# Macaron block: half feed-forward, causal attention, half feed-forward with residual adds

A Trainium2 kernel in raw Bass, and a series of changes to it. Each change is traced through the code, then its result is given.

The kernel prepares the weights as fp16 high and low parts, then runs `PHASES`: a feed-forward pass over tile pairs, causal attention per batch, and a second feed-forward pass. The residual stream stays in `x_sb`, and the working buffers are slices of `arena`. The Vector engine takes normalisation statistics, block maxima, rounding steps and residual adds; Pool computes `rstd` by `pow` and the block scales; ScalarE does Silu, Exp, Abs and copies; TensorE does transposes and products into PSUM. Each engine has its own instruction stream, and counting semaphores such as `x_bn`, `x_stat`, `x_ve`, `z_bn` and `z_ru` order the hand-overs. As a rule a stage for index q waits for a count of q + 1 from its producer and, before it overwrites a single buffer that another engine reads, for a count of q from that reader; for a doubled buffer the second count is lower.

## The inputs

The reference program's inputs, by name, type and shape:

~~~text
L0_attn_x: float32 [4, 2048, 256]
L0_attn_Wq: float32 [256, 256]
L0_attn_Wk: float32 [256, 256]
L0_attn_Wv: float32 [256, 256]
L0_ffn_w_gate: float32 [704, 256]
L0_ffn_w_up: float32 [704, 256]
L0_ffn_w_down: float32 [256, 704]
~~~

## The kernel

This version passes the check below. Parts that the changes do not touch are left out, as marked.

~~~python
import concourse.bass as bass
from concourse import mybir
from contextlib import ExitStack
def macaron_block_kernel(nc, x_in, wq_in, wk_in, wv_in, wg_in, wu_in, wd_in, out):
    f32, f16, bf16, i32 = mybir.dt.float32, mybir.dt.float16, mybir.dt.bfloat16, mybir.dt.int32
    ALU, ACT, AX = mybir.AluOpType, mybir.ActivationFunctionType, mybir.AxisListType
    RMAX = bass.bass_isa.ReduceOp.max
    P = 128
    B, T, D = x_in.shape
    F = wg_in.shape[0]
    NT = B * T // P
    TB = T // P
    NP = NT // 2
    BL = 16
    XB, HB = D // BL, F // BL
    KT = D // P
    FT, FR = F // P, F % P
    WR = 8
    WP = F // WR
    GT = 4
    NG = TB // GT
    GW = GT * P
    HF = F // 2
    LN_EPS = 1e-5
    SCALE_MIN = 1e-12
    SIXTH = 1.0 / 6.0
    NUDGE = 1.0 + 3.0 * 2.0 ** -23
    MAGIC = 2.0 ** 22
    MAGIC_MIN = 1.25 * MAGIC
    SPLIT9 = 2.0 ** 15 + 1.0
    EXP_BITS = 0x7F800000
    INV_BITS = 0x7F000000
    X_UP, H_UP, W_UP = 2.0 ** 10, 2.0 ** 12, 2.0 ** 13
    H_INV_BITS = INV_BITS + (12 << 23) - 2 ** 31
    Y_UP = 2.0 ** 6
    P_LN = 15.0 * 0.6931471805599453
    NEG = -3.0e38
    W_MIN, M_MIN = 2.0 ** -100, 2.0 ** -60
    ATTENTION = -1
    PHASES = (0, ATTENTION, NP)
    GU_ORDER = [(m, kt, pl) for m in range(2) for kt in range(KT) for pl in range(2)]
    WD_HI, WD_LO, WD_MIX, WD_HI_SHIFTED = 0, FT, 2 * FT, 2 * FT + 2
    WD_COLS = [(0, P * m) for m in range(FT)] + [(1, P * m) for m in range(FT)] + [(0, P * FT), (1, P * FT)] + [
        (0, FR + P * m) for m in range(FT)]
    DN_EV = -(-len(WD_COLS) // 4)
    DOWN_STEPS = [(m, w + m) for m in range(FT) for w in (WD_HI, WD_LO)] + [(FT, WD_MIX), (FT, WD_MIX + 1)] + [
        (FT + 1 + m, WD_HI_SHIFTED + m) for m in range(FT)]
    ctx = ExitStack()
    with ctx:
        def sb(name, shape, dt):
            return ctx.enter_context(nc.sbuf_tensor(name, shape, dt))
        def sem(name):
            return ctx.enter_context(nc.semaphore(name))
        x_sb = sb("x_sb", [P, NT * D], f32)
        wguT = sb("wguT", [P, KT, 2, 2 * F], f16)
        wdT = sb("wdT", [P, 3 * FT + 2, D], f16)
        m_sb = sb("m_sb", [P, KT, 2, D], f16)
        wv_sb = sb("wv_sb", [P, KT, 2, D], f16)
        id16 = sb("id16", [P, P], f16)
        id32 = sb("id32", [P, P], f32)
        mask = sb("mask", [P, P], f32)
        cst = sb("cst", [P, 8], f32)
        half_neg = sb("half_neg", [P, GT], f32)
        eps_col = sb("eps_col", [P, GT], f32)
        wait_holder = sb("wait_holder", [P, 1], f32)
        split9 = sb("split9", [P, HB], f32)
        x_up = sb("x_up", [P, GT], f32)
        C_G, C_U, C_D, C_V, C_M = range(5)
        ARENA = 29 * 1024
        arena = sb("arena", [P, ARENA], f32)
        at = [0]
        def carve(cols, dt=f32):
            words = cols if dt in (f32, i32) else (cols + 1) // 2
            words += -words % 8
            v = arena[:, at[0]:at[0] + words]
            at[0] += words
            assert at[0] <= ARENA, at[0]
            return (v if dt == f32 else v.bitcast(dt))[:, 0:cols]
        xst = carve(2 * 6)
        xmv = carve(4)
        xve = carve(2)
        xr = carve(2)
        xz = carve(2 * D)
        xam = carve(2 * XB)
        xsn = carve(2 * XB)
        xri = carve(2 * XB)
        xsp = carve(2 * XB)
        xsa = carve(2 * XB)
        xsd = carve(2 * XB)
        xsh = carve(2 * XB, f16)
        xsl = carve(2 * XB, f16)
        xy = carve(2 * D)
        xe = carve(2 * D, bf16)
        xt = carve(2 * D)
        xg = carve(2 * D, f16)
        xq = carve(2 * 2 * D, f16)
        xT = [carve(2 * 2 * KT * P, f16) for _ in range(2)]
        x_end = at[0]
        sg = [carve(F) for _ in range(2)]
        h = [carve(F) for _ in range(2)]
        hy = [carve(F) for _ in range(2)]
        he = [carve(F, bf16) for _ in range(2)]
        ht = [carve(F) for _ in range(2)]
        hg = [carve(F, f16) for _ in range(2)]
        hq = [carve(2 * F, f16) for _ in range(2)]
        hT = [carve(2 * F, f16) for _ in range(2)]
        ham = [carve(HB) for _ in range(2)]
        hsn = [carve(HB) for _ in range(2)]
        hri = [carve(HB) for _ in range(2)]
        hs = [carve(HB) for _ in range(2)]
        hsp = [carve(HB) for _ in range(2)]
        hsa = [carve(HB) for _ in range(2)]
        hsd = [carve(HB) for _ in range(2)]
        hsh = [carve(HB, f16) for _ in range(2)]
        hsl = [carve(HB, f16) for _ in range(2)]
        hmx = [carve(1) for _ in range(2)]
        hpw = [carve(1) for _ in range(4)]
        hin = [carve(1) for _ in range(2)]
        hfc = [carve(1) for _ in range(2)]
        at[0] = x_end
        raw = [carve(WR * D) for _ in range(2)] + [carve(2 * F)]
        wq_raw, wk_raw, wv_raw = (carve(KT * D) for _ in range(3))
        wqT, wkT = (carve(KT * D) for _ in range(2))
        pe_ = carve(WR * D, bf16)
        pg = carve(WR * D, f16)
        FW = F + FR
        phl = [carve(2 * WR * D, f16) for _ in range(2)] + [carve(2 * 2 * FW, f16)]
        NBW = [WR * XB, WR * XB, 2 * HB]
# ... lines 129 to 141 left out
        NS = TB // GT + 1
        zst = carve(GT * 6)
        zmv = carve(GT * 2)
        zve = carve(GT)
        zrs = carve(GT)
        zru = carve(GT)
        zf = carve(GT * D)
        zq = [carve(GT * D, f16) for _ in range(2)]
# ... lines 150 to 157 left out
        ps = ctx.enter_context(nc.psum_tensor("ps", [P, 8, 512], f32))
# ... lines 159 to 166 left out
        ld_w = [sem(f"loaded_{n}") for n in ("gate", "up", "down", "q", "k", "v")]
        ld_x = [sem(f"loaded_x{b}") for b in range(B)]
        consts_made = sem("consts_made")
        id_zeroed = sem("id_zeroed")
# ... lines 171 to 178 left out
        v_hi, w_floor, m_floor = sem("wv_hi"), sem("w_floor"), sem("m_floor")
        x_bn, x_stat, x_ve, x_rstd, x_z, x_amax, x_sn, x_rin, x_y, x_e, x_t, x_g, x_sp, x_sa, x_sd, x_sh, x_sl, x_q = (
            sem("x_" + n) for n in ("bn", "stats", "var_eps", "rstd", "z", "amax", "nudged", "rin", "y", "e", "t", "g",
                                    "sp", "sa", "sd", "shi", "slo", "q"))
# ... lines 183 to 188 left out
        h_tr, h_T, d_mm, h_fc, res = sem("h_transposed"), sem("h_T_ready"), sem("down_product"), sem("res_factor"), sem("res_added")
        z_bn, z_stat, z_ve, z_rs, z_ru, z_z, z_hi, z_lo = (
            sem("z_" + n) for n in ("bn", "stats", "var_eps", "rstd", "rstd_up", "z", "hi", "lo"))
        aux_mm, aux_hi, aux_lo = sem("aux_product"), sem("aux_hi"), sem("aux_lo")
# ... lines 193 to 198 left out
        def blocks(v, tiles, n):
            return v.rearrange("p (t j b) -> p t b j", t=tiles, j=BL)
        def w_views(m):
            if m < 2:
                src = raw[m][0:WP, :].rearrange("p (r b j) -> p r b j", r=WR, j=BL)
                hl = phl[m][0:WP, :].rearrange("p (l r j b) -> p l r b j", l=2, r=WR, j=BL)
            else:
                src = raw[2].rearrange("p (t b j) -> p t b j", t=2, j=BL)
                hl = phl[2].rearrange("p (l t f) -> p l t f", l=2, t=2)[:, :, :, 0:F].rearrange(
                    "p l t (j b) -> p l t b j", j=BL)
            return src, hl[:, 0], hl[:, 1]
        def col(v, c, rows=P):
            return v[0:rows, c:c + 1]
        def has_next(i, last):
            return not (last and i // GT == NG - 1)
        def fills(last):
            order = []
            for i in range(TB + 1):
                if i < TB and i % GT == 0 and has_next(i, last):
                    order += [("z", i, k) for k in range(KT)]
                if i:
                    order += [("p", i - 1, c) for c in range((i - 1) // GT + 1)]
            return order
        NFILL = len(fills(False))
        NCHUNK = sum(i // GT + 1 for i in range(TB))
        def chunks_before(i):
            return sum(k // GT + 1 for k in range(i))
        def key_slot(c, i):
            return NS - 1 if c == 0 and i < GT else c
        def next_slot(i):
            nxt = i // GT + 1
            return (NS - 1, 0) if nxt == NG else (nxt, nxt % 2)
        x_dram = x_in.rearrange("b (t p) d -> b p t d", p=P)
        o_dram = out.rearrange("b (t p) d -> b p t d", p=P)
        block = ctx.enter_context(nc.Block())
        @block.sync
        def _(sp):
            sp.dma_start(raw[0][0:WP, :], wg_in.rearrange("(p r) k -> p (r k)", r=WR)).then_inc(ld_w[0], 16)
            sp.dma_start(raw[1][0:WP, :], wu_in.rearrange("(p r) k -> p (r k)", r=WR)).then_inc(ld_w[1], 16)
            sp.dma_start(raw[2].rearrange("p (t k) -> p t k", t=2),
                         wd_in.rearrange("(t p) k -> p t k", p=P)).then_inc(ld_w[2], 16)
            for n, (dst, src) in enumerate(((wq_raw, wq_in), (wk_raw, wk_in), (wv_raw, wv_in))):
                sp.dma_start(dst.rearrange("p (t k) -> p t k", t=KT),
                             src.rearrange("(t p) k -> p t k", p=P)).then_inc(ld_w[3 + n], 16)
            for b in range(B):
                sp.dma_start(x_sb[:, b * TB * D:(b + 1) * TB * D].rearrange("p (t d) -> p t d", d=D),
                             x_dram[b]).then_inc(ld_x[b], 16)
            if ATTENTION in PHASES:
                for b in range(B):
                    sp.wait_ge(aux_lo, (4 * b + 1) * GT)
                    if b:
                        sp.wait_ge(pv_chunk, b * NCHUNK)
                    for k in range(KT):
                        sp.dma_start(zT[:, k, :, 0:GW], zT[:, k, :, (NS - 1) * GW:NS * GW]).then_inc(keys_copied, 16)
                    sp.dma_start(vs[:, 0:GT, :, :], vs[:, (NS - 1) * GT:NS * GT, :, :]).then_inc(keys_copied, 16)
            for b in range(B):
                sp.wait_ge(res, NT + (b + 1) * TB)
                sp.dma_start(o_dram[b], x_sb[:, b * TB * D:(b + 1) * TB * D].rearrange("p (t d) -> p t d", d=D)
                             ).then_inc(stored, 16)
            sp.wait_ge(stored, 16 * B)
        def pool_x_rstd(q):
            nc.gpsimd.wait_ge(x_stat, q + 1)
            nc.gpsimd.tensor_tensor(xve, xmv.rearrange("p (t c) -> p t c", c=2)[:, :, 1], eps_col[:, 0:2],
                                    ALU.add).then_inc(x_ve, 1)
            nc.gpsimd.wait_ge(x_ve, q + 1)
            nc.gpsimd.tensor_tensor(xr, xve, half_neg[:, 0:2], ALU.pow).then_inc(x_rstd, 1)
        def pool_x_scale(q):
            g = nc.gpsimd
            g.wait_ge(x_rin, q + 1)
            g.tensor_tensor(blocks(xy, 2, XB), blocks(xz, 2, XB),
                            xri.rearrange("p (t b) -> p t b", t=2).unsqueeze(3).to_broadcast([P, 2, XB, BL]),
                            ALU.mult).then_inc(x_y, 1)
            g.tensor_scalar(xsp, xam, -X_UP * SIXTH, -X_UP * SCALE_MIN, ALU.mult, ALU.min).then_inc(x_sp, 1)
            g.wait_ge(x_sp, q + 1)
            g.tensor_tensor(xsa, xsp, split9[:, 0:2 * XB], ALU.mult).then_inc(x_sa, 1)
            g.wait_ge(x_sa, q + 1)
            g.tensor_tensor(xsd, xsa, xsp, ALU.subtract).then_inc(x_sd, 1)
            g.wait_ge(x_sd, q + 1)
            g.tensor_tensor(xsh, xsa, xsd, ALU.subtract).then_inc(x_sh, 1)
            g.wait_ge(x_sh, q + 1)
            g.tensor_tensor(xsl, xsp, xsh, ALU.subtract).then_inc(x_sl, 1)
        def pool_h(n, u):
            g = nc.gpsimd
            g.wait_ge(h_rin, n + 1)
            g.tensor_tensor(blocks(hy[u], 1, HB), blocks(h[u], 1, HB),
                            hri[u].unsqueeze(1).unsqueeze(3).to_broadcast([P, 1, HB, BL]), ALU.mult).then_inc(h_y, 1)
            g.tensor_scalar(hs[u], ham[u], SIXTH, SCALE_MIN, ALU.mult, ALU.max).then_inc(h_s, 1)
            g.wait_ge(h_s, n + 1)
            g.wait_ge(h_in, n + 1)
            g.tensor_tensor(hsp[u], hs[u], hin[u].to_broadcast([P, HB]), ALU.mult).then_inc(h_sp, 1)
            g.wait_ge(h_sp, n + 1)
            g.tensor_tensor(hsa[u], hsp[u], split9[:, 0:HB], ALU.mult).then_inc(h_sa, 1)
            g.wait_ge(h_sa, n + 1)
            g.tensor_tensor(hsd[u], hsa[u], hsp[u], ALU.subtract).then_inc(h_sd, 1)
            g.wait_ge(h_sd, n + 1)
            g.tensor_tensor(hsh[u], hsa[u], hsd[u], ALU.subtract).then_inc(h_sh, 1)
            g.wait_ge(h_sh, n + 1)
            g.tensor_tensor(hsl[u], hsp[u], hsh[u], ALU.subtract).then_inc(h_sl, 1)
        def pool_z_rstd(g):
            nc.gpsimd.wait_ge(z_stat, g + 1)
            nc.gpsimd.tensor_tensor(zve, zmv.rearrange("p (t c) -> p t c", c=2)[:, :, 1], eps_col[:],
                                    ALU.add).then_inc(z_ve, 1)
            nc.gpsimd.wait_ge(z_ve, g + 1)
            nc.gpsimd.tensor_tensor(zrs, zve, half_neg[:, 0:GT], ALU.pow).then_inc(z_rs, 1)
            nc.gpsimd.wait_ge(z_rs, g + 1)
            nc.gpsimd.tensor_tensor(zru, zrs, x_up[:], ALU.mult).then_inc(z_ru, 1)
        def pool_pair(gp, x23=True, x1=True):
            pool_h(2 * gp, 0)
            if x23:
                pool_x_scale(gp + 2)
            pool_h(2 * gp + 1, 1)
            if x1:
                pool_x_rstd(gp + 3)
        @block.gpsimd
        def _(pool):
            g = nc.gpsimd
            g.memset(am, 0.0)
            g.memset(half_neg[:], -0.5)
            g.memset(eps_col[:], LN_EPS)
            g.memset(split9[:], SPLIT9)
            g.memset(x_up[:], X_UP)
            g.memset(id16[:], 0.0)
            g.memset(id32[:], 0.0)
            g.memset(mask[:], 0.0).then_inc(id_zeroed, 1)
            pool.wait_ge(id_zeroed, 1)
            for v in (id16[:], id32[:]):
                g.affine_select(out=v, in_=v, compare_op=ALU.not_equal, fill=1.0, base=0, pattern=[[-1, P]],
                                channel_multiplier=1)
            g.affine_select(out=mask[:], in_=mask[:], compare_op=ALU.is_ge, fill=NEG, base=0, pattern=[[-1, P]],
                            channel_multiplier=1).then_inc(consts_made, 1)
            pool.wait_ge(w_col, 4)
            g.partition_all_reduce(gam, am, P, RMAX).then_inc(w_gmax, 1)
            pool.wait_ge(m_amax, 1)
            g.partition_all_reduce(mgm, mam, P, RMAX).then_inc(m_gmax, 1)
            for first in PHASES:
                if first == ATTENTION:
                    pool_z_rstd(0)
                    pool_z_rstd(1)
                    with pool.Fori(0, B * NG - 2) as i:
                        pool_z_rstd(i + 2)
                    continue
                for q in range(2):
                    pool_x_rstd(first + q)
                    pool_x_scale(first + q)
                pool_x_rstd(first + 2)
                with pool.Fori(0, NP - 3) as i:
                    pool_pair(i + first)
                pool_pair(first + NP - 3, x1=False)
                pool_pair(first + NP - 2, x23=False, x1=False)
                pool_pair(first + NP - 1, x23=False, x1=False)
        def act_x_e(q):
            nc.scalar.wait_ge(x_y, q + 1)
            if not isinstance(q, int) or q >= 1:
                nc.scalar.wait_ge(x_g, q)
            nc.scalar.activation(xe, xy, ACT.Abs, scale=MAGIC).then_inc(x_e, 1)
        def act_x_T(q, par):
            nc.scalar.wait_ge(x_tr, q + 1)
            if not isinstance(q, int) or q >= 2:
                nc.scalar.wait_ge(g_mm, 2 * q - 2)
                nc.scalar.wait_ge(u_mm, 2 * q - 2)
            nc.scalar.activation(xT[par], ps_xT, ACT.Copy).then_inc(x_T, 1)
        def act_silu(n, u, first):
            nc.scalar.wait_ge(g_mm, n + 1)
            if not first:
                nc.scalar.wait_ge(h_h, n - 1)
            nc.scalar.activation(sg[u].rearrange("p (a c) -> p a c", a=2), ps_gate, ACT.Silu,
                                 scale=cst[:, C_G:C_G + 1]).then_inc(h_silu, 1)
        def act_h_T(n, u):
            nc.scalar.wait_ge(h_tr, n + 1)
            nc.scalar.activation(hT[u], ps_hT[:, 0:2 * F], ACT.Copy).then_inc(h_T, 1)
        def act_h_e(n, u):
            nc.scalar.wait_ge(h_y, n + 1)
            nc.scalar.activation(he[u], hy[u], ACT.Abs, scale=MAGIC).then_inc(h_e, 1)
# ... lines 372 to 383 left out
        def act_z_hi(g):
            nc.scalar.wait_ge(z_z, g + 1)
            nc.scalar.activation(zq[0], zf, ACT.Copy).then_inc(z_hi, 1)
        def aux_dst(u, slot, par):
            if u < KT:
                return [yT[par][:, u, pl, :] for pl in range(2)]
            t = slot * GT + 2 * (u - KT)
            return [vs[:, t:t + 2, pl, :] for pl in range(2)]
        def aux_src(u):
            return ps_a if u < KT else ps_a.rearrange("p (t d) -> p t d", d=D)
        def act_aux_hi(a, u, slot, par):
            nc.scalar.wait_ge(aux_mm, a + 1)
            nc.scalar.activation(aux_dst(u, slot, par)[0], aux_src(u), ACT.Copy, scale=Y_UP / (X_UP * W_UP)
                                 ).then_inc(aux_hi, 1)
        def act_prob(q, i):
            k, w = i % 2, (i + 1) * P
            nc.scalar.wait_ge(s_bias, q + 1)
            nc.scalar.activation(prob[:, 0:w], ps_s[:, 0:w], ACT.Exp, bias=sbias, scale=cst[:, C_M:C_M + 1],
                                 accum_out=rsum[k]).then_inc(p_exp, 1)
            nc.scalar.wait_ge(p_exp, q + 1)
            nc.scalar.activation(pq[k][0][:, 0:w], prob[:, 0:w], ACT.Copy).then_inc(p_hi, 1)
        def act_batch(b, last):
            for i in range(TB):
                g = b * NG + i // GT
                act_prob(b * TB + i, i)
                if has_next(i, last):
                    act_aux_hi((g + 1) * GT + i % GT, i % GT, *next_slot(i))
                if i % GT == 1 and not (last and i // GT >= NG - 2):
                    act_z_hi(g + 2)
        def act_attention(act):
            act_z_hi(0)
            for u in range(GT):
                act_aux_hi(u, u, NS - 1, 0)
            act_z_hi(1)
            with act.Fori(0, B - 1) as b:
                act_batch(b, False)
            act_batch(B - 1, True)
# ... lines 421 to 428 left out
                                     ).then_inc(w_e, 1)
                act.wait_ge(w_q32, m + 1)
                src, hi, _ = w_views(m)
                nc.scalar.activation(hi, src, ACT.Copy).then_inc(w_hi, 1)
            for e, (mm, kt, pl) in enumerate(GU_ORDER):
                act.wait_ge(w_tr, e + 1)
                srcv = ps[:, e % 2, :].bitcast(f16)[:, 0:F].rearrange("p (r u v) -> p v r u", r=WR, v=2)
                dstv = wguT[:, kt, pl, mm * F:(mm + 1) * F].rearrange("p (v r u) -> p v r u", v=2, r=WR)
                for v in range(2):
                    i = nc.scalar.activation(dstv[:, v], srcv[:, v], ACT.Copy)
                i.then_inc(w_ev, 1)
            for e in range(DN_EV):
                act.wait_ge(w_tr, len(GU_ORDER) + e + 1)
                k = min(4, len(WD_COLS) - 4 * e)
                nc.scalar.activation(wdT[:, 4 * e:4 * e + k, :].rearrange("p k n -> p (k n)"),
                                     ps[:, e % 2, :].bitcast(f16)[:, 0:k * D], ACT.Copy).then_inc(w_ev, 1)
            for first in PHASES:
                if first == ATTENTION:
                    act_attention(act)
                    continue
                for q in range(2):
                    act_x_e(first + q)
                    if q == 0:
                        act_x_T(first, 0)
                act_pair(first, 1, first=True)
                with act.Fori(0, (NP - 4) // 2) as i:
                    act_pair(i * 2 + (first + 1), 0)
                    act_pair(i * 2 + (first + 2), 1)
                act_pair(first + NP - 3, 0)
                act_pair(first + NP - 2, 1, x23=False)
                act_pair(first + NP - 1, 0, x23=False, xt_next=False)
                n = 2 * (first + NP)
                act_h_T(n - 2, 0)
                act_h_e(n - 1, 1)
                act_h_T(n - 1, 1)
        V = nc.vector
        def dve_x_stats(q, xcol):
            for t in range(2):
                i = V.bn_stats(xst[:, 6 * t:6 * t + 6], x_sb[:, bass.ds(xcol + t * D, D)])
            i.then_inc(x_bn, 1)
        def dve_x_aggr(q):
            V.wait_ge(x_bn, q + 1)
            if not isinstance(q, int) or q >= 1:
                V.wait_ge(x_ve, q)
            V.memset(wait_holder[:], 0.0)
            for t in range(2):
                i = V.bn_aggr(xmv[:, 2 * t:2 * t + 2], xst[:, 6 * t:6 * t + 6])
            i.then_inc(x_stat, 1)
        def dve_x_z(q, xcol):
            V.wait_ge(x_rstd, q + 1)
            if not isinstance(q, int) or q >= 1:
                V.wait_ge(x_y, q)
            for t in range(2):
                i = V.tensor_scalar(blocks(xz[:, t * D:(t + 1) * D], 1, XB)[:, 0],
                                    x_sb[:, bass.ds(xcol + t * D, D)].rearrange("p (b j) -> p b j", j=BL),
                                    col(xmv, 2 * t), col(xr, t), ALU.subtract, ALU.mult)
            i.then_inc(x_z, 1)
        def dve_x_amax(q):
            V.wait_ge(x_z, q + 1)
            if not isinstance(q, int) or q >= 1:
                V.wait_ge(x_sp, q)
            V.tensor_reduce(xam.rearrange("p (t b) -> p t b", t=2), blocks(xz, 2, XB), axis=AX.X, op=ALU.max,
                            apply_absolute_value=True).then_inc(x_amax, 1)
        def dve_x_nudged(q):
            V.wait_ge(x_amax, q + 1)
            V.tensor_scalar(xsn, xam, SIXTH * NUDGE, SCALE_MIN * NUDGE, ALU.mult, ALU.max).then_inc(x_sn, 1)
        def dve_x_rin(q):
            V.wait_ge(x_sn, q + 1)
            V.reciprocal(xri, xsn).then_inc(x_rin, 1)
        def dve_x_t(q):
            V.wait_ge(x_e, q + 1)
            V.scalar_tensor_tensor(xt, xe, MAGIC_MIN, xy, ALU.max, ALU.add).then_inc(x_t, 1)
        def dve_x_g(q):
            V.wait_ge(x_t, q + 1)
            V.scalar_tensor_tensor(xg, xe, MAGIC_MIN, xt, ALU.max, ALU.subtract).then_inc(x_g, 1)
        def dve_x_q(q, pl):
            if pl == 0:
                V.wait_ge(x_g, q + 1)
                V.wait_ge(x_sl, q + 1)
                if not isinstance(q, int) or q >= 1:
                    V.wait_ge(x_tr, q)
            s = (xsh, xsl)[pl].rearrange("p (t b) -> p t b", t=2)
            for t in range(2):
                i = V.tensor_tensor(xq[:, (2 * t + pl) * D:(2 * t + pl + 1) * D].rearrange("p (j b) -> p j b", j=BL),
                                    xg[:, t * D:(t + 1) * D].rearrange("p (j b) -> p j b", j=BL),
                                    s[:, t, :].unsqueeze(1).to_broadcast([P, BL, XB]), ALU.mult)
            if pl == 1:
                i.then_inc(x_q, 1)
        def dve_h(n, u, first):
            V.wait_ge(u_mm, n + 1)
            V.wait_ge(h_silu, n + 1)
            if not first:
                V.wait_ge(h_y, n - 1)
            V.scalar_tensor_tensor(h[u].rearrange("p (a c) -> p a c", a=2), ps_up, cst[:, C_U:C_U + 1],
                                   sg[u].rearrange("p (a c) -> p a c", a=2), ALU.mult, ALU.mult).then_inc(h_h, 1)
        def dve_h_amax(n, u):
            V.wait_ge(h_h, n + 1)
            V.tensor_reduce(ham[u].unsqueeze(1), blocks(h[u], 1, HB), axis=AX.X, op=ALU.max,
                            apply_absolute_value=True).then_inc(h_amax, 1)
        def dve_h_nudged(n, u):
            V.wait_ge(h_amax, n + 1)
            V.tensor_scalar(hsn[u], ham[u], SIXTH * NUDGE, SCALE_MIN * NUDGE, ALU.mult, ALU.max).then_inc(h_sn, 1)
        def dve_h_rin(n, u):
            V.wait_ge(h_sn, n + 1)
            V.reciprocal(hri[u], hsn[u]).then_inc(h_rin, 1)
        def dve_h_max(n, u):
            V.tensor_reduce(hmx[u], hsn[u], axis=AX.X, op=ALU.max).then_inc(h_mx, 1)
        def dve_h_pow(n, u, w):
            V.wait_ge(h_mx, n + 1)
            V.tensor_scalar(hpw[w].bitcast(i32), hmx[u].bitcast(i32), EXP_BITS, None, ALU.bitwise_and
                            ).then_inc(h_pw, 1)
        def dve_h_inv(n, u, w):
            V.wait_ge(h_pw, n + 1)
            V.tensor_scalar(hin[u].bitcast(i32), hpw[w].bitcast(i32), -1, H_INV_BITS, ALU.mult, ALU.add
                            ).then_inc(h_in, 1)
        def dve_h_t(n, u):
            V.wait_ge(h_e, n + 1)
            V.scalar_tensor_tensor(ht[u], he[u], MAGIC_MIN, hy[u], ALU.max, ALU.add).then_inc(h_t, 1)
        def dve_h_g(n, u):
            V.wait_ge(h_t, n + 1)
            V.scalar_tensor_tensor(hg[u], he[u], MAGIC_MIN, ht[u], ALU.max, ALU.subtract).then_inc(h_g, 1)
        def dve_h_q(n, u, pl, first):
            if pl == 0:
                V.wait_ge(h_g, n + 1)
                V.wait_ge(h_sl, n + 1)
                if not first:
                    V.wait_ge(h_tr, n - 1)
            i = V.tensor_tensor(hq[u][:, pl * F:(pl + 1) * F].rearrange("p (j b) -> p j b", j=BL),
                                hg[u].rearrange("p (j b) -> p j b", j=BL),
                                (hsh, hsl)[pl][u].unsqueeze(1).to_broadcast([P, BL, HB]), ALU.mult)
            if pl == 1:
                i.then_inc(h_q, 1)
        def dve_res_factor(n, u, w):
            V.tensor_scalar(hfc[u], hpw[w], cst[:, C_D:C_D + 1], None, ALU.mult).then_inc(h_fc, 1)
        def dve_res(n, xcol, u):
            V.wait_ge(d_mm, n + 1)
            V.wait_ge(h_fc, n + 1)
            xs = x_sb[:, bass.ds(xcol, D)]
            V.scalar_tensor_tensor(xs, ps_dn, hfc[u], xs, ALU.mult, ALU.add).then_inc(res, 1)
# ... lines 568 to 573 left out
                    dve_h_t(n - 1, v)
                dve_h_amax(n, u)
                if prev:
                    dve_h_g(n - 1, v)
                dve_h_nudged(n, u)
                if prev:
                    dve_h_q(n - 1, v, 0, first)
                dve_h_rin(n, u)
                dve_h_max(n, u)
                if prev:
                    dve_h_q(n - 1, v, 1, first)
                w = n_slot(gp, u)
                dve_h_pow(n, u, w)
                if u == 0 and x23:
                    dve_x_z(gp + 2, (p + 2) * (2 * D))
                if u == 1 and x23:
                    dve_x_t(gp + 2)
                dve_h_inv(n, u, w)
                if u == 0 and x23:
                    dve_x_amax(gp + 2)
                if u == 1 and x1:
                    dve_x_stats(gp + 3, (p + 3) * (2 * D))
                if not first:
                    dve_res_factor(n - 2, u, n_slot(gp, u, back=1))
                if u == 0 and x23:
                    dve_x_nudged(gp + 2)
                if u == 1 and x23:
                    dve_x_g(gp + 2)
                if not first:
                    dve_res(n - 2, (p * 2 + (u - 2)) * D, u)
                if u == 0 and x23:
                    dve_x_rin(gp + 2)
                if u == 1 and x23:
                    dve_x_q(gp + 2, 0)
                    dve_x_q(gp + 2, 1)
                if u == 1 and x1:
                    dve_x_aggr(gp + 3)
        slot_parity = [0]
        def n_slot(gp, u, back=0):
            return (2 * (slot_parity[0] + back) + u) % 4
        def dve_z_stats(g, col):
            for t in range(GT):
                i = V.bn_stats(zst[:, 6 * t:6 * t + 6], x_sb[:, bass.ds(col + t * D, D)])
            i.then_inc(z_bn, 1)
            V.wait_ge(z_bn, g + 1)
            if not isinstance(g, int) or g >= 1:
                V.wait_ge(z_ve, g)
            V.memset(wait_holder[:], 0.0)
            for t in range(GT):
                i = V.bn_aggr(zmv[:, 2 * t:2 * t + 2], zst[:, 6 * t:6 * t + 6])
            i.then_inc(z_stat, 1)
        def dve_z(g, col):
            V.wait_ge(z_ru, g + 1)
            if not isinstance(g, int) or g >= 1:
                V.wait_ge(z_hi, g)
                V.wait_ge(z_lo, g)
            for t in range(GT):
                i = V.tensor_scalar(zf[:, t * D:(t + 1) * D], x_sb[:, bass.ds(col + t * D, D)], zmv[:, 2 * t:2 * t + 1],
                                    zru[:, t:t + 1], ALU.subtract, ALU.mult)
            i.then_inc(z_z, 1)
        def dve_z_lo(g):
            V.wait_ge(z_hi, g + 1)
            V.tensor_tensor(zq[1], zf, zq[0], ALU.subtract).then_inc(z_lo, 1)
        def dve_z_T(k, fill, bank, slot):
            V.wait_ge(t_full, fill + 1)
            V.tensor_copy(zT[:, k, :, slot * GW:(slot + 1) * GW], ps_t[bank].rearrange("p (l c) -> p l c", l=2)
                          ).then_inc(t_read, 1)
        def dve_aux_lo(a, u, slot, par):
            V.wait_ge(aux_hi, a + 1)
            hi, lo = aux_dst(u, slot, par)
            V.scalar_tensor_tensor(lo, aux_src(u), Y_UP / (X_UP * W_UP), hi, ALU.mult, ALU.subtract
                                   ).then_inc(aux_lo, 1)
        def dve_softmax(q, i):
            w = (i + 1) * P
            V.wait_ge(s_mm, q + 1)
            V.tensor_tensor(ps_s[:, w - P:w], ps_s[:, w - P:w], mask[:], ALU.add).then_inc(s_mask, 1)
            V.wait_ge(s_mask, q + 1)
            V.tensor_reduce(smax, ps_s[:, 0:w], axis=AX.X, op=ALU.max, negate=True).then_inc(s_max, 1)
            V.wait_ge(s_max, q + 1)
            V.tensor_scalar(sbias, smax, cst[:, C_M:C_M + 1], P_LN, ALU.mult, ALU.add).then_inc(s_bias, 1)
        def dve_p_lo(q, i):
            k, w = i % 2, (i + 1) * P
            V.wait_ge(p_hi, q + 1)
            V.tensor_tensor(pq[k][1][:, 0:w], prob[:, 0:w], pq[k][0][:, 0:w], ALU.subtract).then_inc(p_lo, 1)
        def dve_p_T(fill, par, bank, chunk, idx):
            V.wait_ge(t_full, fill + 1)
            if idx >= 2:
                V.wait_ge(pv_chunk, chunk - 1)
            V.tensor_copy(pT[par], ps_t[bank]).then_inc(t_read, 1)
        def dve_attention_add(q, i, chunks, col):
            V.reciprocal(rrec, rsum[i % 2]).then_inc(o_rec, 1)
            V.wait_ge(o_rec, q + 1)
            V.tensor_scalar(ofac, rrec, cst[:, C_V:C_V + 1], None, ALU.mult).then_inc(o_fac, 1)
            V.wait_ge(o_fac, q + 1)
            V.wait_ge(pv_chunk, chunks)
            xs = x_sb[:, bass.ds(col, D)]
            V.scalar_tensor_tensor(xs, ps_o, ofac, xs, ALU.mult, ALU.add).then_inc(o_add, 1)
# ... lines 671 to 711 left out
        def _(dve):
# ... lines 713 to 724 left out
            dve.wait_ge(w_gmax, 1)
            V.tensor_scalar(gam, gam, W_MIN, None, ALU.max).then_inc(w_floor, 1)
            dve.wait_ge(w_floor, 1)
            V.tensor_scalar(gpw.bitcast(i32), gam.bitcast(i32), EXP_BITS, None, ALU.bitwise_and).then_inc(w_pow, 1)
            dve.wait_ge(w_pow, 1)
            V.tensor_scalar(gin.bitcast(i32), gpw.bitcast(i32), -1, INV_BITS, ALU.mult, ALU.add).then_inc(w_inv, 1)
            for c, f in ((C_G, 1.0 / (X_UP * W_UP)), (C_U, 1.0 / (X_UP * W_UP)), (C_D, 0.5 / (H_UP * W_UP)),
                         (C_V, 1.0 / Y_UP)):
                V.tensor_scalar(cst[:, c:c + 1], gpw[:, c:c + 1], f, None, ALU.mult)
            dve.wait_ge(w_inv, 1)
            V.tensor_scalar(gup, gin, W_UP, None, ALU.mult)
            V.tensor_scalar(gnu, gin, -W_UP, None, ALU.mult).then_inc(w_cst, 1)
            dve.wait_ge(w_cst, 1)
            wv_hi, wv_lo = (wv_sb[:, :, l, :] for l in range(2))
            wvr = wv_raw.rearrange("p (t k) -> p t k", t=KT)
            V.tensor_scalar(wv_hi, wvr, gup[:, 3:4], None, ALU.mult).then_inc(v_hi, 1)
            for m in range(3):
                rows = WP if m < 2 else P
# ... lines 743 to 746 left out
                dve.wait_ge(w_small, 3 * m + 2)
                V.tensor_scalar(bsp[m][r], bs[m][r], gnu[r, m:m + 1], None, ALU.mult).then_inc(w_small, 1)
                V.reciprocal(bri[m][r], bsn[m][r]).then_inc(w_rin, 1)
                dve.wait_ge(w_rin, m + 1)
# ... lines 751 to 776 left out
            dve.wait_ge(m_gmax, 1)
            V.tensor_scalar(mgm, mgm, M_MIN, None, ALU.max).then_inc(m_floor, 1)
            dve.wait_ge(m_floor, 1)
            V.tensor_scalar(mpw.bitcast(i32), mgm.bitcast(i32), EXP_BITS, None, ALU.bitwise_and).then_inc(m_pow, 1)
            dve.wait_ge(m_pow, 1)
            V.tensor_scalar(min_.bitcast(i32), mpw.bitcast(i32), -1, INV_BITS, ALU.mult, ALU.add).then_inc(m_inv, 1)
            V.tensor_scalar(cst[:, C_M:C_M + 1], mpw, 1.0 / (X_UP * Y_UP) / D ** 0.5, None, ALU.mult)
            dve.wait_ge(m_inv, 1)
            V.tensor_scalar(mup, min_, W_UP, None, ALU.mult).then_inc(m_up, 1)
            dve.wait_ge(m_up, 1)
            m_ps = ps[:, 4, :].rearrange("p (t k) -> p t k", t=KT)
            V.tensor_scalar(m_sb[:, :, 0, :], m_ps, mup, None, ALU.mult).then_inc(m_hi, 1)
            dve.wait_ge(m_hi, 1)
            V.scalar_tensor_tensor(m_sb[:, :, 1, :], m_ps, mup, m_sb[:, :, 0, :], ALU.mult, ALU.subtract
                                   ).then_inc(m_lo, 1)
            for first in PHASES:
# ... lines 793 to 795 left out
                if first == 0:
                    for b in range(B):
                        dve.wait_ge(ld_x[b], 16)
                else:
                    dve.wait_ge(o_add, NT)
# ... lines 801 to 834 left out
        def pe_x_T(q):
            nc.tensor.wait_ge(x_q, q + 1)
            if not isinstance(q, int) or q >= 1:
                nc.tensor.wait_ge(x_T, q)
            for c in range(2 * 2 * KT):
                i = nc.tensor.transpose(ps_xT[:, c * P:(c + 1) * P], xq[:, c * P:(c + 1) * P], id16[:])
            i.then_inc(x_tr, 1)
        def pe_h_T(n, u):
            nc.tensor.wait_ge(h_q, n + 1)
            if not isinstance(n, int) or n >= 1:
                nc.tensor.wait_ge(h_T, n)
            for c in range(2 * F // P):
                i = nc.tensor.transpose(ps_hT[:, c * P:(c + 1) * P], hq[u][:, c * P:(c + 1) * P], id16[:])
            i.then_inc(h_tr, 1)
        def pe_down(n, u):
            nc.tensor.wait_ge(h_T, n + 1)
            if not isinstance(n, int) or n >= 1:
                nc.tensor.wait_ge(res, n)
            for s, (c, w) in enumerate(DOWN_STEPS):
                i = nc.tensor.matmul(ps_dn, hT[u][:, c * P:(c + 1) * P], wdT[:, w, :], start=(s == 0),
                                     stop=(s == len(DOWN_STEPS) - 1))
            i.then_inc(d_mm, 1)
# ... lines 857 to 873 left out
        def gate_up(par, u, which):
            pst = (ps_gate, ps_up)[which]
            xv = xT[par].rearrange("p (t l k c) -> p t l k c", t=2, l=2, k=KT)
            for a in range(2):
                lo = which * F + a * HF
                steps = [(kt, xl, wl) for kt in range(KT) for xl, wl in ((0, 0), (0, 1), (1, 0))]
                for s, (kt, xl, wl) in enumerate(steps):
                    i = nc.tensor.matmul(pst[:, a, :], xv[:, u, xl, kt, :], wguT[:, kt, wl, lo:lo + HF],
                                         start=(s == 0), stop=(s == len(steps) - 1))
            return i
# ... lines 884 to 894 left out
        PASSES = ((0, 0), (0, 1), (1, 0))
# ... lines 896 to 910 left out
        def pe_scores(q, i):
            y = yT[i // GT % 2]
            qc = i % GT * P
            for c in range(i // GT + 1):
                w = min((i + 1) * P - c * GW, GW)
                k0 = key_slot(c, i) * GW
                for s, (k, (yl, zl)) in enumerate((k, p) for k in range(KT) for p in PASSES):
                    m = nc.tensor.matmul(ps_s[:, c * GW:c * GW + w], y[:, k, yl, qc:qc + P], zT[:, k, zl, k0:k0 + w],
                                         start=(s == 0), stop=(s == KT * 3 - 1))
            m.then_inc(s_mm, 1)
        def pe_prob_T(i, c, bank):
            n = min(GT, i + 1 - c * GT)
            for pl in range(2):
                for k in range(n):
                    t = nc.tensor.transpose(ps_t[bank][:, pl * GW + k * P:pl * GW + (k + 1) * P],
                                            pq[i % 2][pl][:, (c * GT + k) * P:(c * GT + k + 1) * P], id16[:])
            return t
        def pe_pv(i, c, par):
            n = min(GT, i + 1 - c * GT)
            for k in range(n):
                vt = key_slot(c, i) * GT + k
                for s, (pl, vl) in enumerate(PASSES):
                    m = nc.tensor.matmul(ps_o, pT[par][:, pl * GW + k * P:pl * GW + (k + 1) * P], vs[:, vt, vl, :],
                                         start=(c == 0 and k == 0 and s == 0),
                                         stop=(c == i // GT and k == n - 1 and s == 2))
            return m
# ... lines 937 to 973 left out
        def pe_attention(pe):
            for k in range(KT):
                pe_z_T(0, k, k, k).then_inc(t_full, 1)
            pe.wait_ge(t_read, KT)
            for u in range(GT):
                pe_aux(u, u, NS - 1)
            with pe.Fori(0, B - 1) as b:
                pe_batch(b, False)
            pe_batch(B - 1, True)
# ... lines 983 to 1037 left out
_INS = ["L0_attn_x", "L0_attn_Wq", "L0_attn_Wk", "L0_attn_Wv", "L0_ffn_w_gate", "L0_ffn_w_up", "L0_ffn_w_down"]
def kernel(**inputs):
# ... lines 1040 to 1045 left out
    for name in _INS:
        a = _np.ascontiguousarray(inputs[name])
        arrays[f"in_{name}_dram"] = a
        args.append(nc.dram_tensor(f"in_{name}_dram", a.shape, _mybir.dt.from_np(a.dtype), kind="ExternalInput").ap())
    out = nc.dram_tensor("out_0_dram", inputs["L0_attn_x"].shape, _mybir.dt.float32, kind="ExternalOutput").ap()
# ... lines 1051 to 1054 left out
~~~

## The check

Each version is built for the chip and then run in the instruction-level simulator with its race detector on. The run must end, and the outputs must be finite and agree with the reference within bounds. A version can fail by a data race (a PSUM bank conflict among them), a semaphore race, a deadlock, NaN or inf, wrong values, a read of memory that it has not written, or a refusal by the build. The simulator fills memory that was never written with NaN and refuses most reads of bytes that still belong to an earlier tile.

## Change 1, to the kernel above

~~~diff
--- before.py
+++ after.py
@@ -258,7 +258,7 @@
             sp.wait_ge(stored, 16 * B)
         def pool_x_rstd(q):
             nc.gpsimd.wait_ge(x_stat, q + 1)
-            nc.gpsimd.tensor_tensor(xve, xmv.rearrange("p (t c) -> p t c", c=2)[:, :, 1], eps_col[:, 0:2],
+            nc.gpsimd.tensor_scalar(xve, xmv.rearrange("p (t c) -> p t c", c=2)[:, :, 1], LN_EPS, None,
                                     ALU.add).then_inc(x_ve, 1)
             nc.gpsimd.wait_ge(x_ve, q + 1)
             nc.gpsimd.tensor_tensor(xr, xve, half_neg[:, 0:2], ALU.pow).then_inc(x_rstd, 1)
@@ -301,7 +301,7 @@
             nc.gpsimd.wait_ge(z_ve, g + 1)
             nc.gpsimd.tensor_tensor(zrs, zve, half_neg[:, 0:GT], ALU.pow).then_inc(z_rs, 1)
             nc.gpsimd.wait_ge(z_rs, g + 1)
-            nc.gpsimd.tensor_tensor(zru, zrs, x_up[:], ALU.mult).then_inc(z_ru, 1)
+            nc.gpsimd.tensor_scalar(zru, zrs, X_UP, 1.0, ALU.mult, ALU.mult).then_inc(z_ru, 1)
         def pool_pair(gp, x23=True, x1=True):
             pool_h(2 * gp, 0)
             if x23:
@@ -314,9 +314,6 @@
             g = nc.gpsimd
             g.memset(am, 0.0)
             g.memset(half_neg[:], -0.5)
-            g.memset(eps_col[:], LN_EPS)
-            g.memset(split9[:], SPLIT9)
-            g.memset(x_up[:], X_UP)
             g.memset(id16[:], 0.0)
             g.memset(id32[:], 0.0)
             g.memset(mask[:], 0.0).then_inc(id_zeroed, 1)
~~~

The change replaces the `eps_col` operand in `pool_x_rstd` and the `x_up` operand in `pool_z_rstd` with immediates, and deletes the memsets of `eps_col`, `split9` and `x_up`. Two things are to be checked: whether every remaining read of `eps_col`, `split9` and `x_up` finds values written earlier, and whether the `tensor_scalar` forms give `xve` and `zru` the values the `tensor_tensor` forms gave.

`eps_col`, `split9` and `x_up` come from `sb`, and the three deleted Pool memsets were their only printed writers. The one printed reader of `x_up`, the `zru` line, now takes an immediate. `eps_col` keeps a reader, since `pool_z_rstd` still adds `eps_col[:]`. `split9` keeps two: `split9[:, 0:2 * XB]` for `xsa` in `pool_x_scale` and `split9[:, 0:HB]` for `hsa` in `pool_h`.

The immediates themselves are right. `xve` still receives the variance plus `LN_EPS`, and `zru` receives `zrs` times 1024 and then times 1.0, which is exact.

`PHASES` begins with 0, so Pool runs `pool_x_rstd(0)` and then `pool_x_scale(0)`. There the wait on `x_sp` covers `xsp`, and the next multiply reads `split9`, which nothing has filled. This read is met first: `pool_h` follows both opening `pool_x_scale` calls, and the unwritten `eps_col` is read only in the attention phase.

Verdict: it reads memory that it has not written, or goes out of bounds.

Result: the version read memory that it had not written, or went out of bounds.

~~~text
RuntimeError: Attempt to read data for sbuf tensor split9 (id: 18) accessed memory that's uninitialized
~~~

## Change 2, to the kernel above

~~~diff
--- before.py
+++ after.py
@@ -618,7 +618,6 @@
             V.wait_ge(z_bn, g + 1)
             if not isinstance(g, int) or g >= 1:
                 V.wait_ge(z_ve, g)
-            V.memset(wait_holder[:], 0.0)
             for t in range(GT):
                 i = V.bn_aggr(zmv[:, 2 * t:2 * t + 2], zst[:, 6 * t:6 * t + 6])
             i.then_inc(z_stat, 1)
~~~

The change deletes the memset of `wait_holder` that stood in `dve_z_stats` between the waits on `z_bn` and `z_ve` and the `bn_aggr` loop. Two things are to be checked: whether the wait on `z_bn` alone makes all of `zst` visible to the first `bn_aggr`, and whether the wait on `z_ve` still keeps `bn_aggr` from overwriting `zmv` before `pool_z_rstd` has read it.

`dve_z_stats` issues `GT` = 4 `bn_stats` into `zst`, and only the last carries `.then_inc(z_bn, 1)`. Vector instructions go through one strict FIFO, so the fourth completes after the other three. The Trainium skill's VectorE page says that the flush between two Vector ops does not make a same-engine read-after-write safe, and that a semaphore does. `V.wait_ge(z_bn, g + 1)` is that semaphore, and it still stands before the first `bn_aggr`. The memset wrote only `wait_holder`, which no printed line reads, so no data passed through it.

For `zmv`, the reader on Pool is the `zve` add in `pool_z_rstd`, which increments `z_ve` once per group when it completes. From group 1 on, `V.wait_ge(z_ve, g)` demands g increments, one for each of groups 0 to g - 1. That wait also still precedes the loop in the Vector stream, so group g overwrites `zmv` only after Pool has read group g - 1. The other printed reader of `zmv`, `dve_z`, is on the Vector stream itself, whose order the change leaves as it was. Group 0 has no earlier group to protect.

Verdict: it passes the check.

Result: the version passed the check.

## Change 3, to the kernel above

~~~diff
--- before.py
+++ after.py
@@ -258,7 +258,7 @@
             sp.wait_ge(stored, 16 * B)
         def pool_x_rstd(q):
             nc.gpsimd.wait_ge(x_stat, q + 1)
-            nc.gpsimd.tensor_tensor(xve, xmv.rearrange("p (t c) -> p t c", c=2)[:, :, 1], eps_col[:, 0:2],
+            nc.gpsimd.tensor_scalar(xve, xmv.rearrange("p (t c) -> p t c", c=2)[:, :, 1], LN_EPS, None,
                                     ALU.add).then_inc(x_ve, 1)
             nc.gpsimd.wait_ge(x_ve, q + 1)
             nc.gpsimd.tensor_tensor(xr, xve, half_neg[:, 0:2], ALU.pow).then_inc(x_rstd, 1)
@@ -270,7 +270,7 @@
                             ALU.mult).then_inc(x_y, 1)
             g.tensor_scalar(xsp, xam, -X_UP * SIXTH, -X_UP * SCALE_MIN, ALU.mult, ALU.min).then_inc(x_sp, 1)
             g.wait_ge(x_sp, q + 1)
-            g.tensor_tensor(xsa, xsp, split9[:, 0:2 * XB], ALU.mult).then_inc(x_sa, 1)
+            g.tensor_scalar(xsa, xsp, SPLIT9, 1.0, ALU.mult, ALU.mult).then_inc(x_sa, 1)
             g.wait_ge(x_sa, q + 1)
             g.tensor_tensor(xsd, xsa, xsp, ALU.subtract).then_inc(x_sd, 1)
             g.wait_ge(x_sd, q + 1)
~~~

The change computes `xve` in `pool_x_rstd` and `xsa` in `pool_x_scale` with `tensor_scalar` and the immediates `LN_EPS` and `SPLIT9`, instead of reading `eps_col` and `split9`. Two things are to be checked: whether `xsa` keeps the fp32 rounding on which the split into `xsh` and `xsl` rests, and whether `tensor_scalar` with `None` as second scalar adds exactly `LN_EPS` to the strided `xmv` view.

`SPLIT9` is 2^15 + 1 = 32769, which fp32 holds exactly, and `split9` was filled with the same number. The Trainium skill's GPSIMD page says that ordinary elementwise work computes in fp32, so `xsp * SPLIT9` is rounded as the product with the buffer was. The second multiply by 1.0 alters no value. `xsa` remains an fp32 buffer of `2 * XB` columns, and the waits on `x_sp`, `x_sa`, `x_sd` and `x_sh` are unchanged. The subtractions therefore leave `xsh` with 24 - 15 = 9 significant bits, which fit fp16, and `xsl` with the remainder, rounded to fp16.

The `xve` source is the view `[:, :, 1]` of `xmv`, two variances two words apart, and `xve` has two columns. The form with an immediate, `None` and one operation is the one that `V.tensor_scalar(gam, gam, W_MIN, None, ALU.max)` uses: only the first operation applies. `LN_EPS` becomes the fp32 number that `eps_col` holds. `x_stat` still orders the read, and `x_ve` still marks its end.

Verdict: it passes the check.

Result: the version passed the check.
